# A change to a kernel

A Trainium2 kernel in raw Bass. Each change is traced through the code before it is run; then its result is given, and at the end why.

## The inputs

From the reference program:

~~~python
kernel_name = 'mk_lm_tower_d1_tok_ids2048_r4_0e961c'
~~~

The reference program's inputs, by name, type and shape:

~~~text
x: int32 [2, 1024]
L0_tok_emb_table: float32 [128, 512]
L0_tok_norm_weight: float32 [512]
L0_tok_proj_weight: float32 [512, 512]
L0_attn_wq: float32 [512, 512]
L0_attn_wk: float32 [512, 128]
L0_attn_wv: float32 [512, 128]
L0_attn_wo: float32 [512, 512]
L0_ffn_w_gate: float32 [2048, 512]
L0_ffn_w_up: float32 [2048, 512]
L0_ffn_w_down: float32 [512, 2048]
~~~

## The kernel

This version passes the check below. Parts that the changes do not touch are left out, as marked.

~~~python
import concourse.bass as bass
from concourse import mybir
from contextlib import ExitStack
ALU = mybir.AluOpType
ACT = mybir.ActivationFunctionType
AX = mybir.AxisListType
F32 = mybir.dt.float32
# ... lines 8 to 14 stand in the diff
HID = 2048
TOK = B * SEQ
DC = D // P
HC = HID // P
TILES = TOK // P
BLK = 256
TPB = BLK // P
BLOCKS = TOK // BLK
# ... lines 23 to 28 left out
CH = 1024
NCH = 24
SHIFT = 3 * CH
# ... lines 32 to 35 left out
POOL_HALVES = tuple(i for i in range(FIRST_HALVES, NCH) if i % 2 == 0)
EPS_RMS, EPS_LN = 1e-6, 1e-5
# ... lines 38 to 43 stand in the diff
YT_SLOT = (12, 20)
FIRST_SLOTS = dict(wo=(19, 21), ln=(21, 21), xhat=(21, 21), xn=(22, 23), fetch=(21, 22), m=(23, 3))
# ... lines 46 to 54 stand in the diff
    ctx = ExitStack()
    with ctx:
# ... lines 57 to 60 left out
        wbuf = sb("ffn_weights", 2 * NCH * CH + SHIFT, F16)
        gated = sb("gated_split", 2 * HC * BLK, F16)
        gth, gtl = (gated[:, i * HC * BLK:(i + 1) * HC * BLK].rearrange("p (j n) -> p j n", j=HC) for i in (0, 1))
        Wo = sb("wo_split", 2 * DC * D, F16)
        Woh, Wol = (Wo[:, i * DC * D:(i + 1) * DC * D].rearrange("p (c n) -> p c n", c=DC) for i in (0, 1))
        act = sb("xnT_and_h1", 2 * 4096 + 4 * 1024, F16)
        xTh, xTl = ([act[:, b * 2048 + i * 1024:b * 2048 + (i + 1) * 1024].rearrange("p (c n) -> p c n", c=DC)
# ... lines 68 to 80 left out
        ident = sb("ident", P, F32)
# ... lines 82 to 87 left out
        ag, g2, th = ([agth[:, (2 * i + j) * BLK:(2 * i + j + 1) * BLK] for j in (0, 1)] for i in (0, 1, 2))
# ... lines 89 to 91 left out
        sc = sb("scales", 64, F32)
        pm = sb("part_max", 64, F32)
        idx = sb("indices", 3 * TILES, I32)
        idx_x, idx_l, idx_g = (idx[:, i * TILES:(i + 1) * TILES] for i in range(3))
# ... lines 96 to 99 left out
        def half(i, h):
            return wbuf[:, i * 2 * CH + h * CH:i * 2 * CH + (h + 1) * CH]
        def gu_w(j, up, c, h):
            return half(j, h)[:, up * 512 + c * P:up * 512 + (c + 1) * P]
        def dn_w(j, h):
            return half(16 + j // 2, h)[:, (j % 2) * D:(j % 2 + 1) * D]
        outs = [wbuf[:, NCH * 2 * CH + i * 1024:NCH * 2 * CH + (i + 1) * 1024].bitcast(F32) for i in range(2)]
        g32 = gated[:, :].bitcast(F32)
        t_proj = g32[:, 0:2048].rearrange("p (k n) -> p k n", k=DC)
        t_projc = g32[:, 2048:4096].rearrange("p (k n) -> p k n", k=DC)
        L0 = g32[:, 0:4096]
        a32 = act[:, :].bitcast(F32)
        t_w = a32[:, 0:3072].rearrange("p (k n) -> p k n", k=DC)
# ... lines 113 to 118 stand in the diff
        t_row = WT[:, 0:3072]
        t_q = WT[:, 0:2048]
# ... lines 121 to 132 left out
        t_junk = raw_pair(9).bitcast(F16)
        t_sq = raw_pair(8).bitcast(F16)
        t_diag32 = agth[:, 0:P]
# ... lines 136 to 145 left out
        t_xl = q0f[:, 1250:1266]
        t_xg = q0f[:, 1266:1282]
        t_ri = q0f[:, 1282:1298].bitcast(I32)
        t_rhi = q0f[:, 1298:1314].bitcast(I32)
        t_rlo = q0f[:, 1314:1330].bitcast(I32)
# ... lines 151 to 153 left out
        ps = ctx.enter_context(nc.psum_tensor("banks", [P, 8 * 512], F32))
        bank = [ps[:, i * 512:(i + 1) * 512] for i in range(8)]
        bank16 = [b.bitcast(F16) for b in bank]
        f_bank = bank[0:3]
        b_Q, b_S, b_PV, b_tail = bank16[3], bank[4:6], bank[6], bank[7]
        def tail(t):
            return f_bank[0] if t == 0 else b_tail
        x_in, emb_in, embT_in, nw_in, w_in, wo_in = (sem(n) for n in ("x_in", "emb_in", "embT_in", "nw_in", "wqkv_in", "wo_in"))
        proj_in = [sem(f"proj{i}_in") for i in range(DC)]
        ffn_in = [sem(f"ffn_pair{i}_in") for i in range(12)]
# ... lines 164 to 172 stand in the diff
        rows_in, mL_in, mG_in = ([sem(f"{n}{k}_in") for k in range(TPB)] for n in ("token_rows", "local_max", "group_max"))
        m_rdy, mstep = sem("m_ready"), sem("m_step")
# ... lines 175 to 186 left out
        s_q, s_k, s_v, s_wo, s_g, s_u, s_d = (col(8 + i) for i in range(7))
        r_q, r_k, r_v = (col(16 + i) for i in range(3))
        c_exp, c_vo, c_tanh, c_gu, c_out, c_a = (col(20 + i) for i in range(6))
        POWQ, POWV, POWWO, POWG, POWD = 40, 42, 43, 44, 47
        def pw(i):
            return sc[:, i:i + 1]
        block = ctx.enter_context(nc.Block())
        @block.sync
        def _(sp):
            sp.dma_start(idx_x, x_col).then_inc(x_in, 16)
            sp.dma_start(e_embT.rearrange("p (k u) -> p k u", k=DC), embT).then_inc(embT_in, 16)
            sp.dma_start(t_nw, nw).then_inc(nw_in, 16)
            for k in range(DC):
                sp.dma_start(t_proj[:, k, :], projT[k * P:(k + 1) * P, :]).then_inc(proj_in[k], 16)
            sp.dma_start(e_emb, emb).then_inc(emb_in, 16)
            sp.dma_start(t_w, wqkv).then_inc(w_in, 16)
            def load_pair(i):
                sp.dma_start(raw_pair(i), ffn_w[i]).then_inc(ffn_in[i], 16)
# ... lines 205 to 214 stand in the diff
            for i in range(8):
                load_pair(i)
            write_table(0)
            for k in range(TPB):
                for landed in (rows_in[k], mL_in[k], mG_in[k]):
                    sp.wait_ge(landed, 16)
            sp.wait_ge(tab["gu_sq"], 16)
            load_pair(8)
            load_pair(9)
            sp.wait_ge(tab["seen_mm"], 1)
            load_pair(10)
            sp.wait_ge(tab["wo_lo"], 1)
            load_pair(11)
            write_table(1)
            for t in range(TILES):
                sp.wait_ge(fin_rdy, t + 1)
                sp.dma_start(out[t * P:(t + 1) * P, :], outs[t % 2]).then_inc(stored[t % 2], 16)
            for k in range(TPB):
                sp.wait_ge(stored[k], 16 * BLOCKS)
        @block.gpsimd
        def _(pool):
            g = nc.gpsimd
# ... lines 237 to 242 stand in the diff
            pool.wait_ge(consts, 3)
            g.affine_select(out=t_tri[:, 0:512], in_=t_tri[:, 0:512], compare_op=ALU.is_ge, fill=0.0, base=0,
# ... lines 245 to 247 left out
            g.affine_select(out=ident[:, :], in_=ident[:, :], compare_op=ALU.not_equal, fill=1.0, base=0,
                            pattern=[[-1, P]], channel_multiplier=1).then_inc(consts, 1)
            g.memset(t_q, 0.0).then_inc(tab["zeroed"], 1)
            g.memset(t_kst, 0.0)
            kst = t_kst.rearrange("p (g c) -> p g c", g=KV)
            g.memset(Va3[:, :, 2 * HD:PVW], 1.0).then_inc(tab["zeroed"], 1)
            pool.wait_ge(tab["zeroed"], 2)
            g.memset(kst[:, :, MROW:MROW + 2], ONE_K).then_inc(tab["zeroed"], 1)
            for kk in (KstA[:, :], KstB[:, :], *KbA):
                g.memset(kk, 0.0)
# ... lines 258 to 265 stand in the diff
                    pool.wait_ge(h1_rdy, t - TPB + 1)
# ... lines 267 to 292 stand in the diff
                pool.wait_ge(ffn_in[i // 2], 16)
                if i == 16:
                    pool.wait_ge(tab["dn_scaled"], 1)
# ... lines 296 to 298 left out
            def phase(n, att, ffn, m):
                at = FIRST_SLOTS if n == 0 else LATER_SLOTS
                for s in range(SLOTS):
                    if ffn and 1 <= s <= HC:
# ... lines 303 to 305 left out
                        g.tensor_tensor(gtl[:, j, :], g2[j % 2], gth[:, j, :], ALU.subtract).then_inc(gt_lo, 1)
                    if att and 1 <= s <= UPB:
                        V = n * UPB + s - 1
                        pool.wait_ge(wt_hi, V + 1)
                        g.tensor_tensor(WTl[V % RING], E[V % RING][:, :], WTh[V % RING], ALU.subtract).then_inc(wt_lo, 1)
                    if att and 5 <= s < UPB + 5 and s % 2 == 1:
# ... lines 312 to 319 left out
                        g.tensor_tensor(yv, pv[:, :, 0:HD], pv[:, :, HD:2 * HD], ALU.add).then_inc(num_rdy, 1)
# ... lines 321 to 325 left out
                    for k in range(TPB):
                        t = n * TPB + k
                        if att and s == at["fetch"][k] and t + TPB < TILES:
                            if t + TPB == TILES // B:
                                pool.wait_ge(g_out[1], 16)
                                for i in range(4):
                                    pool.wait_ge(l_out[1][i], 16)
                            fetch_rows(t + TPB)
                            fetch_max(t + TPB)
                    if n == 1:
# ... lines 336 to 344 stand in the diff
            phase(BLOCKS, False, True, BLOCKS - 1)
        @block.scalar
        def _(actq):
            a = nc.scalar
            for k in range(DC):
                actq.wait_ge(proj_in[k], 16)
                a.activation(t_junk[:, 512 * k:512 * (k + 1)], t_proj[:, k, :], ACT.Copy, scale=-1.0 / D,
                             accum_out=t_pmean[:, k:k + 1]).then_inc(tab["pmean"], 1)
            actq.wait_ge(emb_in, 16)
            a.activation(t_junk[:, 2048:2560], e_emb, ACT.Square, accum_out=st[:, 0:1]).then_inc(tab["ssq"], 1)
            for i in range(4):
                actq.wait_ge(tab["counts"], i + 1)
                a.activation(cT[:, i * 512:(i + 1) * 512], bank[i], ACT.Copy, scale=C_UP).then_inc(tab["counts_ev"], 1)
# ... lines 358 to 365 stand in the diff
                actq.wait_ge(ffn_in[i], 16)
                src = raw_pair(i).rearrange("p (c m n) -> p m c n", c=2, m=2)
                for m in range(2):
                    u = 2 * i + m
                    if u >= 2:
                        actq.wait_ge(tab["gu_sq"], u - 1)
# ... lines 372 to 378 stand in the diff
            actq.wait_ge(tab["cols"], 1)
            actq.wait_ge(tab["zeroed"], 4)
            kv3 = bank[6][:, 0:256].rearrange("p (i g d) -> p i g d", i=2, d=HD)
            for c in (0, 2):
                a.activation(kst[:, :, c, :], kv3[:, 0], ACT.Copy, scale=r_k).then_inc(tab["kh"], 1)
            a.activation(Va3[:, :, 0:HD], kv3[:, 1], ACT.Copy, scale=r_v).then_inc(tab["vh"], 1)
            qt = t_q.rearrange("p (h c d) -> p h c d", h=HEADS, d=HD)
            actq.wait_ge(tab["qm"], 1)
            q3 = bank[7].rearrange("p (h d) -> p h d", d=HD)
            for c in (0, 1):
                a.activation(qt[:, :, c, :], q3, ACT.Copy, scale=r_q).then_inc(tab["qh"], 1)
# ... lines 390 to 395 stand in the diff
            a.activation(t_QT[:, 0:1024], bank16[6], ACT.Copy).then_inc(tab["qT_ev"], 1)
            actq.wait_ge(tab["scaled"], 1)
            a.activation(Wo[:, 0:DC * D], t_wo, ACT.Copy, scale=s_wo).then_inc(tab["wo_hi"], 1)
            actq.wait_ge(tab["kn"], 1)
            a.activation(KstA[0:64, :], bank16[5][0:64, :], ACT.Copy).then_inc(tab["kn_ev"], 1)
            actq.wait_ge(tab["kn_ev"], 1)
            a.activation(KstB[64:128, :], bank16[5][64:128, :], ACT.Copy).then_inc(tab["kn_ev"], 1)
            for i in range(2, 5):
                squares(i)
            for i in range(5, 8):
                squares(i)
            def split_high(i):
                actq.wait_ge(ffn_in[i // 2], 16)
                if i == 0:
                    actq.wait_ge(tab["gu_scaled"], 1)
                    for b in range(B):
                        actq.wait_ge(g_out[b], 16)
                if i == 16:
                    actq.wait_ge(tab["dn_scaled"], 1)
                if i >= 2:
                    actq.wait_ge(split_lo, i - 1)
                last = a.activation(half(i, 0)[:, 0:512], raw(i)[:, 0:512], ACT.Copy, scale=s_g if i < 16 else s_d)
                if i not in POOL_HALVES:
                    last = a.activation(half(i, 0)[:, 512:1024], raw(i)[:, 512:1024], ACT.Copy, scale=s_u if i < 16 else s_d)
                last.then_inc(split_hi, 1)
            def phase(n, att, ffn, m):
                at = FIRST_SLOTS if n == 0 else LATER_SLOTS
                for s in range(SLOTS):
                    if ffn and 1 <= s <= HC:
                        j = s - 1
                        i = m * HC + j
                        actq.wait_ge(gu_rdy, i + 1)
                        if i > 1:
                            actq.wait_ge(a_rdy, i - 1)
                        a.activation(th[j % 2], f_bank[j % 3][:, 0:BLK], ACT.Tanh, scale=c_tanh).then_inc(th_rdy, 1)
                    if att and s < UPB:
                        V = n * UPB + s
                        actq.wait_ge(scores, V + 1)
                        if V >= RING:
                            actq.wait_ge(wt_lo, V - RING + 1)
                        a.activation(E[V % RING][:, :], b_S[V % 2], ACT.Exp, scale=c_exp).then_inc(exp_done, 1)
                    if ffn and 1 <= s <= HC:
                        j = s - 1
                        actq.wait_ge(g2_rdy, m * HC + j + 1)
                        a.activation(gth[:, j, :], g2[j % 2], ACT.Copy).then_inc(gt_hi, 1)
                    if att and 1 <= s <= UPB:
                        V = n * UPB + s - 1
                        actq.wait_ge(w_rdy, V + 1)
                        if V >= RING:
                            actq.wait_ge(pv_rdy, V - RING + 1)
                        a.activation(WTh[V % RING], E[V % RING][:, :], ACT.Copy).then_inc(wt_hi, 1)
                    if att and 4 <= s < UPB + 4 and s % 2 == 0:
                        i = (s - 4) // 2
                        k, gp = divmod(i, 4)
                        actq.wait_ge(pv_rdy, n * UPB + 2 * i + 2)
                        t = n * TPB + k
                        if gp == 0 and t >= TPB:
                            actq.wait_ge(y_rdy, t - TPB + 1)
                        w = 2 * REP * PVW
                        a.activation(PVs[k][:, gp * w:(gp + 1) * w], b_PV[:, 0:w], ACT.Copy).then_inc(pv_ev, 1)
                    for k in range(TPB):
                        t = n * TPB + k
                        if att and s == YT_SLOT[k]:
                            actq.wait_ge(yt_rdy, t + 1)
                            if t > 0:
                                actq.wait_ge(wo_rdy, t)
                            a.activation(yT[:, 0:D], tail(t), ACT.Copy).then_inc(yt_hi, 1)
                        if att and s == at["xn"][k]:
                            actq.wait_ge(xt_rdy, t + 1)
                            if t == 0:
                                actq.wait_ge(tab["groups"], 2)
                                for i in range(4):
                                    actq.wait_ge(l_out[1][i], 16)
                            if n >= 2:
                                actq.wait_ge(gu_rdy, (n - 1) * HC)
                            a.activation(xTh[n % 2][:, :, k * P:(k + 1) * P], tail(t).rearrange("p (c n) -> p c n", c=DC),
                                         ACT.Copy, scale=X_UP).then_inc(xt_hi, 1)
# ... lines 473 to 483 left out
        def _(dve):
            v = nc.vector
            steps = [0]
            def link(ins):
                steps[0] += 1
                ins.then_inc(vstep, 1)
                dve.wait_ge(vstep, steps[0])
            def rsqrt(half_x, y0, tmp):
                link(v.tensor_scalar(tmp.bitcast(I32), half_x.bitcast(I32), 1, None, ALU.logical_shift_right))
                link(v.tensor_scalar(y0.bitcast(I32), tmp.bitcast(I32), -1.0, RSQRT_MAGIC, ALU.mult, ALU.add))
                for _ in range(NEWTON):
                    link(v.scalar_tensor_tensor(tmp, y0, y0, half_x, ALU.mult, ALU.mult))
                    link(v.scalar_tensor_tensor(y0, tmp, 1.5, y0, ALU.subtract, ALU.mult))
            def rsqrt_pair(half_x, y0, tmp):
                for k in range(2):
                    last = v.tensor_scalar(tmp[k].bitcast(I32), half_x[k].bitcast(I32), 1, None, ALU.logical_shift_right)
                link(last)
                for k in range(2):
                    last = v.tensor_scalar(y0[k].bitcast(I32), tmp[k].bitcast(I32), -1.0, RSQRT_MAGIC, ALU.mult, ALU.add)
                link(last)
                for _ in range(NEWTON):
                    for k in range(2):
                        last = v.scalar_tensor_tensor(tmp[k], y0[k], y0[k], half_x[k], ALU.mult, ALU.mult)
                    link(last)
# ... lines 508 to 521 stand in the diff
                link(v.tensor_scalar(d.bitcast(I32), d.bitcast(I32), 0x7F800000, None, ALU.bitwise_and))
                link(v.reciprocal(sc[:, 60:60 + n], d))
            dve.wait_ge(x_in, 16)
            link(v.tensor_copy(t_xc, idx_x))
            dve.wait_ge(consts, 3)
            v.tensor_tensor(t_on.rearrange("p (t u) -> p t u", t=TILES),
                            t_iota_r.unsqueeze(1).broadcast_to([P, TILES, VOCAB]),
                            t_xc.unsqueeze(2).broadcast_to([P, TILES, VOCAB]), ALU.is_equal).then_inc(tab["onehot"], 1)
            dve.wait_ge(embT_in, 16)
            dve.wait_ge(nw_in, 16)
            v.tensor_tensor(t_eT, t_eT, t_nw.unsqueeze(2).broadcast_to([P, DC, VOCAB]), ALU.mult).then_inc(tab["eT"], 1)
            for k in range(DC):
                dve.wait_ge(tab["pmean"], k + 1)
                v.tensor_scalar(t_projc[:, k, :], t_proj[:, k, :], t_pmean[:, k:k + 1], None, ALU.add).then_inc(tab["projc"], 1)
            link(v.tensor_scalar(t_u256, t_u256, -1.0 / 256.0, None, ALU.mult))
            v.tensor_scalar(t_xg, t_xc, 8.0, None, ALU.mult)
            dve.wait_ge(consts, 6)
            v.tensor_scalar(t_uneg, id16[:, :], t_u256, None, ALU.mult)
# ... lines 540 to 548 stand in the diff
            for b in range(B):
                last = v.tensor_scalar(t_diag[:, b * P:(b + 1) * P], id16[:, :], t_rank[:, b:b + 1], None, ALU.mult)
            link(last)
            v.tensor_scalar(st[:, 25:26], t_u256, 1.0, None, ALU.mult).then_inc(tab["diag"], 1)
            dve.wait_ge(tab["p"], 1)
            link(v.bn_stats(st[:, 8:14], bank[4]))
            link(v.bn_aggr(st[:, 14:16], st[:, 8:14]))
            mean, var = st[:, 14:15], st[:, 15:16]
            v.tensor_scalar(st[:, 20:21], var, 0.5, None, ALU.mult)
            link(v.scalar_tensor_tensor(st[:, 16:17], mean, mean, var, ALU.mult, ALU.add))
# ... lines 559 to 574 stand in the diff
            link(last)
# ... lines 576 to 597 stand in the diff
                o = (1 - b) * 1024
                dve.wait_ge(tab["kb"], b + 1)
                v.tensor_copy(KbA[b][0:64, :], ps[0:64, o:o + 1024]).then_inc(tab["kb_ev"], 1)
                v.tensor_copy(KbB[b][64:128, :], ps[64:128, o:o + 1024]).then_inc(tab["kb_ev"], 1)
            key_table(0)
# ... lines 603 to 611 stand in the diff
                dve.wait_ge(tab["s_tab"], b + 1)
                v.tensor_copy(L[:, 0], S[:, 0]).then_inc(tab["scan"], 1)
# ... lines 614 to 621 stand in the diff
                link(v.memset(G[:, 0, :], NEG))
                dve.wait_ge(tab["scan"], 16 * b + 16)
                for j in range(1, 8):
                    last = v.tensor_tensor(G[:, j, :], G[:, j - 1, :], L[:, 15, j - 1, :], ALU.max)
# ... lines 626 to 654 stand in the diff
                if i in POOL_HALVES:
                    dve.wait_ge(split_hi_up, POOL_HALVES.index(i) + 1)
                if i > 0:
                    dve.wait_ge(split_lo, i)
                if i < 16:
                    v.scalar_tensor_tensor(half(i, 1)[:, 0:512], raw(i)[:, 0:512], s_g, half(i, 0)[:, 0:512],
                                           ALU.mult, ALU.subtract)
                    v.scalar_tensor_tensor(half(i, 1)[:, 512:1024], raw(i)[:, 512:1024], s_u, half(i, 0)[:, 512:1024],
                                           ALU.mult, ALU.subtract).then_inc(split_lo, 1)
                else:
                    v.scalar_tensor_tensor(half(i, 1), raw(i), s_d, half(i, 0), ALU.mult, ALU.subtract).then_inc(split_lo, 1)
            def place_max(t):
# ... lines 667 to 677 left out
                v.scalar_tensor_tensor(at[:, :, :, MROW + 1], mm, -1.0 / ONE_K, at[:, :, :, MROW], ALU.mult,
                                       ALU.subtract).then_inc(m_rdy, 1)
# ... lines 680 to 685 left out
            def store_rows(t):
# ... lines 687 to 690 left out
                v.scalar_tensor_tensor(outs[k], f_bank[1 + k], c_out, h1[t % 4], ALU.mult, ALU.add).then_inc(fin_rdy, 1)
            def phase(n, att, ffn, m):
                at = FIRST_SLOTS if n == 0 else LATER_SLOTS
                for s in range(SLOTS):
# ... lines 695 to 698 left out
                    if ffn and 1 <= s <= HC:
# ... lines 700 to 702 left out
                        v.scalar_tensor_tensor(ag[j % 2], th[j % 2], 1.0, f_bank[j % 3][:, 0:BLK], ALU.add,
                                               ALU.mult).then_inc(a_rdy, 1)
# ... lines 705 to 711 stand in the diff
                        t = n * TPB + s // UPT
# ... lines 713 to 716 left out
                    if att and 5 <= s < UPB + 5 and s % 2 == 1:
# ... lines 718 to 723 left out
                        v.reciprocal(rden[k][:, 8 * i:8 * i + 8], PVs[k][:, i * w:(i + 1) * w]
                                     .rearrange("p (h c) -> p h c", c=PVW)[:, :, 2 * HD]).then_inc(rd_rdy, 1)
                    for k in range(TPB):
                        t = n * TPB + k
                        if att and s == YT_SLOT[k]:
                            dve.wait_ge(yt_hi, t + 1)
                            v.tensor_tensor(yT[:, D:2 * D], tail(t), yT[:, 0:D], ALU.subtract).then_inc(yt_lo, 1)
                        if att and s == at["ln"][k]:
                            dve.wait_ge(wo_rdy, t + 1)
                            if t == 0:
                                for i in range(4):
                                    dve.wait_ge(l_out[1][i], 16)
                            if t >= 4:
                                dve.wait_ge(fin_rdy, t - 3)
                            v.scalar_tensor_tensor(h1[t % 4], tail(t), c_vo, h0g[k], ALU.mult, ALU.add).then_inc(h1_rdy, 1)
# ... lines 739 to 748 left out
                        if att and s == at["xn"][k]:
                            dve.wait_ge(xt_hi, t + 1)
                            v.scalar_tensor_tensor(xTl[n % 2][:, :, k * P:(k + 1) * P], tail(t).rearrange("p (c n) -> p c n", c=DC),
                                                   X_UP, xTh[n % 2][:, :, k * P:(k + 1) * P], ALU.mult, ALU.subtract).then_inc(xt_lo, 1)
# ... lines 753 to 763 left out
                    if n == 1:
                        for i in SPLIT_NEXT.get(s - 1, ()):
# ... lines 766 to 772 stand in the diff
                    if n == 0 and s == DN_SCALE_SLOT:
# ... lines 774 to 780 left out
            store_rows(TILES - 1)
        @block.tensor
        def _(pe):
            t = nc.tensor
            on = t_on.rearrange("p (t u) -> p t u", t=TILES)
# ... lines 786 to 788 left out
            for q in range(4):
                b, top = divmod(q, 2)
                for e in range(4 * (top + 1)):
                    src = on[:, b * per + e, :]
# ... lines 793 to 799 left out
            for k in range(DC):
                pe.wait_ge(proj_in[k], 16)
                last = t.matmul(bank[4], t_eT[:, k, :], t_proj[:, k, :], start=k == 0, stop=k == DC - 1)
            last.then_inc(tab["p"], 1)
            for m in range(DC):
                for k in range(DC):
                    if m == 0:
                        pe.wait_ge(tab["projc"], k + 1)
                    last = t.matmul(bank[5][:, m * P:(m + 1) * P], t_projc[:, k, m * P:(m + 1) * P], t_eT[:, k, :],
                                    start=k == 0, stop=k == DC - 1)
# ... lines 810 to 815 stand in the diff
            pe.wait_ge(tab["diag"], 1)
            for b in range(B):
                o = bank[0][:, b * P:(b + 1) * P]
# ... lines 819 to 821 left out
            pe.wait_ge(w_in, 16)
            pe.wait_ge(tab["pcT_ev"], 1)
# ... lines 824 to 829 stand in the diff
            pe.wait_ge(tab["kl"], 1)
# ... lines 831 to 834 left out
            def key_tables(b):
                for g in range(KV):
                    o = ps[:, (1 - b) * 1024 + g * P:(1 - b) * 1024 + (g + 1) * P]
                    for a in range(2):
                        last = t.matmul(o[a * STK:(a + 1) * STK], t_kst[:, g * STK:(g + 1) * STK], t_perm[:, b * P:(b + 1) * P],
# ... lines 840 to 847 stand in the diff
                    last = t.transpose(bank16[6 + i][:, p * P:(p + 1) * P], t_q[:, (8 * i + p) * P:(8 * i + p + 1) * P], id16[:, :])
                last.then_inc(tab["qT"], 1)
            pe.wait_ge(tab["index"], 1)
# ... lines 851 to 862 left out
            pe.wait_ge(tab["h0"], 1)
# ... lines 864 to 869 left out
            pe.wait_ge(tab["scan"], 16)
            for q in range(8):
# ... lines 872 to 877 stand in the diff
                if V > 0:
# ... lines 879 to 905 left out
            def phase(n, att, ffn, m):
                at = FIRST_SLOTS if n == 0 else LATER_SLOTS
                for s in range(SLOTS):
# ... lines 909 to 914 left out
                    for k in range(TPB):
# ... lines 916 to 923 left out
                        if att and s == at["wo"][k]:
                            pe.wait_ge(yt_lo, tl + 1)
                            if tl == 0:
                                pe.wait_ge(tab["wo_lo"], 1)
                            for c in range(DC):
                                yh, yl = (yT[:, i * D + c * P:i * D + (c + 1) * P] for i in (0, 1))
                                t.matmul(tail(tl), yh, Woh[:, c, :], start=c == 0, stop=False)
                                t.matmul(tail(tl), yh, Wol[:, c, :], start=False, stop=False)
                                last = t.matmul(tail(tl), yl, Woh[:, c, :], start=False, stop=c == DC - 1)
                            last.then_inc(wo_rdy, 1)
                        if att and s == at["xn"][k]:
                            pe.wait_ge(xn_rdy, tl + 1)
                            for c in range(DC):
                                last = t.transpose(tail(tl)[:, c * P:(c + 1) * P], xn[:, c * P:(c + 1) * P], ident[:, :])
# ... lines 938 to 944 stand in the diff
                        for u in range(*GRAM[s]):
# ... lines 946 to 948 left out
                            last = t.matmul(f_bank[2][:, 0:P], w, w, start=u == 0, stop=u == 63)
                        if s == max(GRAM):
                            last.then_inc(tab["gram"], 1)
                    if ffn and s < HC:
                        i = m * HC + s
                        if s == 0:
                            pe.wait_ge(xt_lo, m * TPB + TPB)
# ... lines 956 to 962 stand in the diff
                            pe.wait_ge(g2_rdy, i - 2)
                        if m == 0:
                            pe.wait_ge(split_lo, s + 1)
                        for up in range(2):
                            o = f_bank[s % 3][:, up * BLK:(up + 1) * BLK]
                            for c in range(DC):
# ... lines 969 to 971 left out
                                last = t.matmul(o, wl, xTh[m % 2][:, c, :], start=False, stop=c == DC - 1)
# ... lines 973 to 1031 left out
~~~

## The check

Each version is built for the chip and then run in the instruction-level simulator with its race detector on. The run must end, and the outputs must be finite and agree with the reference within bounds. A version can fail by a data race, a semaphore race, a deadlock, NaN or inf, wrong values, a read of memory that it has not written, or a refusal by the build. The simulator fills memory that was never written with NaN and refuses most reads of bytes that still belong to an earlier tile.

## Change 1, to the kernel above

~~~diff
--- before.py
+++ after.py
@@ -8,7 +8,6 @@
 F16 = mybir.dt.float16
 I32 = mybir.dt.int32
 U32 = mybir.dt.uint32
-ABSMAX = bass.bass_isa.ReduceOp.max
 P = 128
 B, SEQ, VOCAB, D = 2, 1024, 128, 512
 HEADS, KV, HD = 32, 8, 16
@@ -38,6 +37,7 @@
 NEG = -3.0e38
 X_UP = 2.0 ** 11
 C_UP = 32.0
+QKV_UP = 512.0
 ONE_K = 2.0 ** 14
 SEEN_MAX = 1.5
 TINY = 1e-30
@@ -46,9 +46,11 @@
 LATER_SLOTS = dict(wo=(13, 21), ln=(14, 21), xhat=(15, 21), xn=(16, 23), fetch=(18, 22), m=(22, 3))
 SPLIT_FIRST = {17: (0,), 19: (1, 2), 22: (3, 4)}
 SPLIT_NEXT = {**{s: (s + 5,) for s in range(17)}, 17: (22, 23)}
-FILL = {0: 3, 1: 3, 2: 3, 3: 2, 4: 2, 5: 2, 19: 4, 20: 4, 21: 8, 22: 8}
+FILL = {2: 3, 3: 2, 4: 2, 5: 2, 19: 4, 20: 4, 21: 8, 22: 8}
 GRAM = {s: (6 * (s - 6), min(64, 6 * (s - 5))) for s in range(6, 17)}
-DN_BOUND_SLOT, DN_RED_SLOT, DN_SCALE_SLOT = 18, 20, 22
+DN_BOUND_SLOT, DN_SUM_SLOT, DN_SCALE_SLOT = 18, 20, 22
+GU_SCALE_SLOT, GROUPS_SLOT = 1, 3
+PIECES = ((0, 5), (5, 10), (10, 14), (14, 16))
 RSQRT_MAGIC = float(0x5F3759DF - (1 << 22) - (1 << 31))
 NEWTON = 3
 def lm_block(nc, x_col, embT, emb, nw, projT, wqkv, wo, ffn_w, out, tok_tab, l_tab0, l_tab1, g_tab0, g_tab1):
@@ -113,6 +115,7 @@
         L1 = a32[:, 0:4096]
         t_wo = raw_pair(11)
         gpre = wbuf[:, 0:1024].bitcast(F32)
+        ones32 = act[:, 8192:8192 + 2 * P].bitcast(F32)
         e_emb, e_embT, e_pcT = (E[i][:, :] for i in range(3))
         t_eT = e_embT.rearrange("p (k u) -> p k u", k=DC)
         t_pcT = e_pcT.rearrange("p (k u) -> p k u", k=DC)
@@ -164,9 +167,10 @@
         consts, vstep = sem("consts"), sem("vector_step")
         tab = {n: sem("tab_" + n) for n in (
             "onehot", "counts", "counts_ev", "ssq", "pmean", "projc", "eT", "p", "pcT", "pcT_ev", "kv", "qm", "cols",
-            "h0", "kh", "vh", "kl", "vl", "qh", "qlow", "zeroed", "bounds", "reduced", "scaled", "wo_hi", "wo_lo", "nseen", "diag",
+            "h0", "kh", "vh", "kl", "vl", "qh", "qlow", "zeroed", "ones", "qkv_sq", "qkv_sum", "wo_sq", "wo_sum", "scaled",
+            "wo_hi", "wo_lo", "nseen", "diag",
             "key", "perm", "seen_mm", "index", "kn", "kn_ev", "kb", "kb_ev", "qT", "qT_ev", "s_tab", "scan", "groups",
-            "gu_sq", "gu_max", "gu_red", "gu_scaled", "gram", "dn_max", "dn_red", "dn_scaled", "xidx")}
+            "gu_sq", "gu_sum", "gu_scaled", "gram", "dn_diag", "dn_sum", "dn_scaled")}
         tok_out, g_out = sem("token_table_written"), [sem(f"group_table{b}_written") for b in range(2)]
         l_out = [[sem(f"local_table{b}_{i}_written") for i in range(4)] for b in range(2)]
         split_hi, split_hi_up, split_lo = sem("split_hi"), sem("split_hi_up"), sem("split_lo")
@@ -205,10 +209,9 @@
             def write_table(b):
                 l_dram = (l_tab0, l_tab1)[b].rearrange("(x r) h -> x (r h)", x=P)
                 g_dram = (g_tab0, g_tab1)[b].rearrange("(x j) h -> x (j h)", x=P)
-                for i in range(4):
-                    sp.wait_ge(tab["scan"], 16 * b + 4 * i + 4)
-                    sp.dma_start(l_dram[:, i * 1024:(i + 1) * 1024],
-                                 (L0, L1)[b][:, i * 1024:(i + 1) * 1024]).then_inc(l_out[b][i], 16)
+                for i, (lo, hi) in enumerate(PIECES):
+                    sp.wait_ge(tab["scan"], 16 * b + hi)
+                    sp.dma_start(l_dram[:, lo * 256:hi * 256], (L0, L1)[b][:, lo * 256:hi * 256]).then_inc(l_out[b][i], 16)
                 sp.wait_ge(tab["groups"], b + 1)
                 sp.dma_start(g_dram, gpre[:, b * 256:(b + 1) * 256]).then_inc(g_out[b], 16)
             sp.dma_start(t_wo, wo).then_inc(wo_in, 16)
@@ -237,6 +240,7 @@
             g.iota(t_iota_r, [[1, P]], base=0, channel_multiplier=0, allow_small_or_imprecise_dtypes=True)
             g.iota(t_u256, [[1, 1]], base=0, channel_multiplier=1, allow_small_or_imprecise_dtypes=True).then_inc(consts, 1)
             g.memset(t_tri, 1.0)
+            g.memset(ones32, 1.0).then_inc(tab["ones"], 1)
             g.memset(ident[:, :], 0.0)
             g.memset(id16[:, :], 0.0).then_inc(consts, 1)
             g.memset(t_one1, 1.0).then_inc(consts, 1)
@@ -258,8 +262,6 @@
             for kk in KbB:
                 last = g.memset(kk, 0.0)
             last.then_inc(tab["zeroed"], 1)
-            pool.wait_ge(tab["bounds"], 3)
-            g.partition_all_reduce(pm[:, 36:40], pm[:, 32:36], P, ABSMAX).then_inc(tab["reduced"], 1)
             def fetch_rows(t):
                 k = t % TPB
                 if t >= TPB:
@@ -267,26 +269,30 @@
                 g.indirect_dma_start(out=QG[k][:, :].bitcast(F32), out_offset=None, in_=tok_tab,
                                      in_offset=bass.IndirectOffsetOnAxis(ap=idx_x[:, t:t + 1].bitcast(U32), axis=0)
                                      ).then_inc(rows_in[k], 16)
-            def fetch_max(t):
+            def fetch_local(t):
                 k = t % TPB
-                if t >= TPB:
-                    pool.wait_ge(m_rdy, t - TPB + 1)
                 g.indirect_dma_start(out=mL[k][:, :], out_offset=None, in_=(l_tab0, l_tab1)[t * P // SEQ],
                                      in_offset=bass.IndirectOffsetOnAxis(ap=idx_l[:, t:t + 1].bitcast(U32), axis=0)
                                      ).then_inc(mL_in[k], 16)
+            def fetch_group(t):
+                k = t % TPB
                 g.indirect_dma_start(out=mG[k][:, :], out_offset=None, in_=(g_tab0, g_tab1)[t * P // SEQ],
                                      in_offset=bass.IndirectOffsetOnAxis(ap=idx_g[:, t:t + 1].bitcast(U32), axis=0)
                                      ).then_inc(mG_in[k], 16)
-            pool.wait_ge(tab["gu_max"], 1)
-            g.partition_all_reduce(pm[:, 44:46], pm[:, 40:42], P, ABSMAX).then_inc(tab["gu_red"], 1)
+            def fetch_max(t):
+                pool.wait_ge(m_rdy, t - TPB + 1)
+                fetch_local(t)
+                fetch_group(t)
             pool.wait_ge(tok_out, 16)
             pool.wait_ge(tab["index"], 1)
             fetch_rows(0)
             for i in range(4):
                 pool.wait_ge(l_out[0][i], 16)
+            fetch_local(0)
             pool.wait_ge(g_out[0], 16)
-            fetch_max(0)
-            fetch_max(1)
+            fetch_group(0)
+            fetch_local(1)
+            fetch_group(1)
             pool.wait_ge(tab["s_tab"], 2)
             fetch_rows(1)
             def split_high(i):
@@ -336,9 +342,6 @@
                         for i in SPLIT_NEXT.get(s, ()):
                             if i in POOL_HALVES:
                                 split_high(i)
-                    if n == 0 and s == DN_RED_SLOT:
-                        pool.wait_ge(tab["dn_max"], 1)
-                        g.partition_all_reduce(pm[:, 51:52], pm[:, 50:51], P, ABSMAX).then_inc(tab["dn_red"], 1)
             phase(0, True, False, 0)
             for n in range(1, BLOCKS):
                 phase(n, True, True, n - 1)
@@ -358,8 +361,10 @@
                 a.activation(t_seen[:, i * 512:(i + 1) * 512], bank[i], ACT.Sign,
                              accum_out=t_nseen[:, i:i + 1]).then_inc(tab["nseen"], 1)
             actq.wait_ge(w_in, 16)
-            a.activation(t_junk[:, 2560:3072].rearrange("p (k n) -> p k n", k=DC), t_w[:, :, 128:256], ACT.Square,
-                         accum_out=pm[:, 34:35]).then_inc(tab["bounds"], 1)
+            for i, (lo, hi) in enumerate(((256, 768), (0, 128), (128, 256))):
+                a.activation((act[:, 8448:8448 + 2048], t_junk[:, 2560:3072], t_junk[:, 3072:3584])[i]
+                             .rearrange("p (k n) -> p k n", k=DC), t_w[:, :, lo:hi], ACT.Square,
+                             accum_out=pm[:, 32 + i:33 + i]).then_inc(tab["qkv_sq"], 1)
             actq.wait_ge(tab["pcT"], 1)
             a.activation(e_pcT, bank[5], ACT.Copy).then_inc(tab["pcT_ev"], 1)
             def squares(i):
@@ -372,7 +377,7 @@
                     a.activation(t_sq[:, (2 + u % 2) * CH:(3 + u % 2) * CH].rearrange("p (c n) -> p c n", c=2), src[:, m],
                                  ACT.Square, accum_out=pm[:, u:u + 1]).then_inc(tab["gu_sq"], 1)
             actq.wait_ge(wo_in, 16)
-            a.activation(t_sq[:, 0:2 * CH], t_wo, ACT.Square, accum_out=pm[:, 35:36]).then_inc(tab["bounds"], 1)
+            a.activation(t_sq[:, 0:2 * CH], t_wo, ACT.Square, accum_out=pm[:, 35:36]).then_inc(tab["wo_sq"], 1)
             squares(0)
             kst = t_kst.rearrange("p (g c d) -> p g c d", g=KV, d=HD)
             actq.wait_ge(tab["kv"], 1)
@@ -390,6 +395,7 @@
             a.activation(t_h0, bank[4], ACT.Copy, scale=c_a).then_inc(tab["h0"], 1)
             squares(1)
             actq.wait_ge(tab["h0"], 1)
+            actq.wait_ge(tab["qh"], 2)
             actq.wait_ge(tab["qlow"], 1)
             a.dma_start(tok_tab, t_row.bitcast(F32)).then_inc(tok_out, 16)
             actq.wait_ge(tab["qT"], 1)
@@ -508,14 +514,9 @@
                     for k in range(2):
                         last = v.scalar_tensor_tensor(y0[k], tmp[k], 1.5, y0[k], ALU.subtract, ALU.mult)
                     link(last)
-            def powers(dst, src, n):
-                link(v.tensor_scalar(sc[:, 52:52 + n], pm[:, src:src + n], TINY, None, ALU.max))
-                link(v.tensor_scalar(sc[:, dst:dst + n].bitcast(I32), sc[:, 52:52 + n].bitcast(I32),
-                                     0x7F800000, None, ALU.bitwise_and))
-                link(v.reciprocal(sc[:, 56:56 + n], sc[:, dst:dst + n]))
-            def root_powers(dst, src, n):
+            def root_powers(dst, bound, n):
                 d = sc[:, dst:dst + n]
-                link(v.tensor_scalar(sc[:, 52:52 + n], pm[:, src:src + n], TINY, None, ALU.max))
+                link(v.tensor_scalar(sc[:, 52:52 + n], bound, TINY, None, ALU.max))
                 link(v.tensor_scalar(d.bitcast(I32), sc[:, 52:52 + n].bitcast(I32), 1, 0x7FC00000,
                                      ALU.logical_shift_right, ALU.bitwise_and))
                 link(v.tensor_scalar(d.bitcast(I32), d.bitcast(I32), float(127 << 22), None, ALU.add))
@@ -540,9 +541,6 @@
             link(v.tensor_scalar(t_xl, t_xc, 128.0, None, ALU.mult))
             dve.wait_ge(tab["ssq"], 1)
             link(v.tensor_scalar(st[:, 2:3], st[:, 0:1], 0.5 * EPS_RMS / D, 0.5 * EPS_RMS * EPS_RMS, ALU.mult, ALU.add))
-            dve.wait_ge(w_in, 16)
-            v.tensor_reduce(pm[:, 32:33], t_w[:, :, 256:768], AX.XY, ALU.max, apply_absolute_value=True)
-            v.tensor_reduce(pm[:, 33:34], t_w[:, :, 0:128], AX.XY, ALU.max, apply_absolute_value=True).then_inc(tab["bounds"], 1)
             dve.wait_ge(tab["nseen"], 4)
             link(v.tensor_reduce(t_rank, t_nseen.rearrange("p (b c) -> p b c", b=B), AX.X, ALU.add))
             v.tensor_scalar(t_key, t_rank, t_u256, None, ALU.add)
@@ -559,16 +557,18 @@
             link(v.tensor_scalar(st[:, 17:18], st[:, 16:17], 0.5, st[:, 2:3], ALU.mult, ALU.add))
             link(v.scalar_tensor_tensor(st[:, 21:22], st[:, 17:18], EPS_LN, st[:, 20:21], ALU.mult, ALU.add))
             rsqrt_pair((st[:, 17:18], st[:, 21:22]), (c_a, st[:, 24:25]), (st[:, 19:20], st[:, 23:24]))
-            dve.wait_ge(tab["reduced"], 1)
-            powers(POWQ, 36, 2)
-            root_powers(POWV, 38, 2)
-            v.tensor_scalar(sc[:, 8:10], sc[:, 56:58], 4.0, None, ALU.mult)
-            v.tensor_scalar(s_wo, sc[:, 61:62], 2.0 ** 14, None, ALU.mult)
-            link(v.tensor_scalar(s_v, sc[:, 60:61], 32.0, None, ALU.mult))
+            dve.wait_ge(tab["qkv_sum"], 1)
+            root_powers(POWQ, bank[2][:, 0:3], 3)
+            link(v.tensor_scalar(sc[:, 8:11], sc[:, 60:63], QKV_UP, None, ALU.mult))
             v.tensor_scalar(sc[:, 16:19], sc[:, 8:11], st[:, 24:25], None, ALU.mult).then_inc(tab["cols"], 1)
-            v.tensor_scalar(c_exp, pw(POWQ), pw(POWQ + 1), 2.0 ** -6, ALU.mult, ALU.mult)
-            v.tensor_scalar(c_vo, pw(POWV), pw(POWWO), 2.0 ** -19, ALU.mult, ALU.mult).then_inc(tab["scaled"], 1)
-            dve.wait_ge(tab["cols"], 1)
+            v.tensor_scalar(c_exp, pw(POWQ), pw(POWQ + 1), 0.25 / QKV_UP ** 2, ALU.mult, ALU.mult)
+            dve.wait_ge(tab["seen_mm"], 1)
+            link(v.tensor_scalar(t_ri, bank[1][:, 0:TILES], 1.0, None, ALU.subtract))
+            v.tensor_scalar(t_rhi, t_ri, 4, None, ALU.logical_shift_right)
+            link(v.tensor_scalar(t_rlo, t_ri, 15, 3, ALU.bitwise_and, ALU.logical_shift_left))
+            v.tensor_tensor(idx_g, t_rhi, t_xg, ALU.add)
+            link(v.tensor_tensor(t_xl, t_rlo, t_xl, ALU.add))
+            v.tensor_tensor(idx_l, t_rhi, t_xl, ALU.add).then_inc(tab["index"], 1)
             dve.wait_ge(tab["key"], 1)
             for b in range(B):
                 last = v.tensor_scalar(t_cmp[:, b * P:(b + 1) * P], bank[0][:, b * P:(b + 1) * P], t_key[:, b:b + 1], None, ALU.is_gt)
@@ -576,22 +576,19 @@
             link(v.tensor_reduce(t_rank, t_cmp.rearrange("p (b u) -> p b u", b=B), AX.X, ALU.add))
             for b in range(B):
                 v.tensor_scalar(t_perm[:, b * P:(b + 1) * P], t_iota_r, t_rank[:, b:b + 1], None, ALU.is_equal).then_inc(tab["perm"], 1)
-            dve.wait_ge(tab["seen_mm"], 1)
-            link(v.tensor_scalar(t_ri, bank[1][:, 0:TILES], 1.0, None, ALU.subtract))
-            v.tensor_scalar(t_rhi, t_ri, 4, None, ALU.logical_shift_right)
-            link(v.tensor_scalar(t_rlo, t_ri, 15, 3, ALU.bitwise_and, ALU.logical_shift_left))
-            v.tensor_tensor(idx_g, t_rhi, t_xg, ALU.add)
-            link(v.tensor_tensor(t_xl, t_rlo, t_xl, ALU.add))
-            v.tensor_tensor(idx_l, t_rhi, t_xl, ALU.add).then_inc(tab["index"], 1)
             kst = t_kst.rearrange("p (g c d) -> p g c d", g=KV, d=HD)
             kv3 = bank[6][:, 0:256].rearrange("p (i g d) -> p i g d", i=2, d=HD)
             dve.wait_ge(tab["kh"], 2)
             dve.wait_ge(tab["vh"], 1)
             v.scalar_tensor_tensor(kst[:, :, 1, :], kv3[:, 0], r_k, kst[:, :, 0, :], ALU.mult, ALU.subtract).then_inc(tab["kl"], 1)
             v.scalar_tensor_tensor(Va3[:, :, HD:2 * HD], kv3[:, 1], r_v, Va3[:, :, 0:HD], ALU.mult, ALU.subtract).then_inc(tab["vl"], 1)
+            dve.wait_ge(tab["wo_sum"], 1)
+            root_powers(POWWO, bank[2][:, 64:65], 1)
+            v.tensor_scalar(s_wo, sc[:, 60:61], 2.0 ** 14, None, ALU.mult)
+            v.tensor_scalar(c_vo, pw(POWV), pw(POWWO), 2.0 ** -14 / QKV_UP, ALU.mult, ALU.mult).then_inc(tab["scaled"], 1)
             qt = t_q.rearrange("p (h c d) -> p h c d", h=HEADS, d=HD)
             q3 = bank[7].rearrange("p (h d) -> p h d", d=HD)
-            dve.wait_ge(tab["qh"], 2)
+            dve.wait_ge(tab["qh"], 1)
             v.scalar_tensor_tensor(qt[:, :, 2, :], q3, r_q, qt[:, :, 0, :], ALU.mult, ALU.subtract).then_inc(tab["qlow"], 1)
             dve.wait_ge(tab["zeroed"], 4)
             def key_table(b):
@@ -603,9 +600,6 @@
             dve.wait_ge(tab["qT"], 2)
             v.tensor_copy(t_QT[:, 1024:2048], bank16[7]).then_inc(tab["qT_ev"], 1)
             key_table(1)
-            dve.wait_ge(tab["wo_hi"], 1)
-            v.scalar_tensor_tensor(Wo[:, DC * D:2 * DC * D], t_wo, s_wo, Wo[:, 0:DC * D], ALU.mult,
-                                   ALU.subtract).then_inc(tab["wo_lo"], 1)
             def scan(b):
                 L = (L0, L1)[b].rearrange("p (i j h) -> p i j h", i=16, j=8)
                 S = ps[:, :].rearrange("p (h j i) -> p i j h", h=HEADS, j=8)
@@ -614,8 +608,6 @@
                 for i in range(1, 16):
                     dve.wait_ge(tab["scan"], 16 * b + i)
                     v.tensor_tensor(L[:, i], S[:, i], L[:, i - 1], ALU.max).then_inc(tab["scan"], 1)
-                    if b == 1 and i == 6:
-                        weight_scales()
             def prefix_groups(b):
                 L = (L0, L1)[b].rearrange("p (i j h) -> p i j h", i=16, j=8)
                 G = gpre[:, b * 256:(b + 1) * 256].rearrange("p (j h) -> p j h", j=8)
@@ -626,29 +618,30 @@
                     if j < 7:
                         link(last)
                 last.then_inc(tab["groups"], 1)
-            def weight_bounds():
-                dve.wait_ge(tab["gu_sq"], 16)
-                v.tensor_reduce(pm[:, 40:42], pm[:, 0:16].rearrange("p (i m) -> p m i", m=2), AX.X,
-                                ALU.max).then_inc(tab["gu_max"], 1)
+            def wo_low():
+                dve.wait_ge(tab["wo_hi"], 1)
+                v.scalar_tensor_tensor(Wo[:, DC * D:2 * DC * D], t_wo, s_wo, Wo[:, 0:DC * D], ALU.mult,
+                                       ALU.subtract).then_inc(tab["wo_lo"], 1)
             def weight_scales():
-                dve.wait_ge(tab["gu_red"], 1)
-                root_powers(POWG, 44, 2)
+                dve.wait_ge(tab["gu_sum"], 1)
+                link(v.tensor_reduce(pm[:, 44:46], f_bank[1][:, 0:16].rearrange("p (i m) -> p m i", m=2), AX.X, ALU.max))
+                root_powers(POWG, pm[:, 44:46], 2)
                 v.tensor_scalar(sc[:, 12:14], sc[:, 60:62], 2.0 ** 14, None, ALU.mult)
                 v.tensor_scalar(c_tanh, pw(POWG), 2.0 ** -26, None, ALU.mult)
                 v.tensor_scalar(c_gu, pw(POWG), pw(POWG + 1), None, ALU.mult).then_inc(tab["gu_scaled"], 1)
                 dve.wait_ge(tab["gu_scaled"], 1)
             def down_bound():
                 dve.wait_ge(tab["gram"], 1)
-                link(v.tensor_tensor(t_diag32, f_bank[2][:, 0:P], ident[:, :], ALU.mult))
-                v.tensor_reduce(pm[:, 50:51], t_diag32, AX.X, ALU.max).then_inc(tab["dn_max"], 1)
+                v.tensor_tensor(t_diag32, f_bank[2][:, 0:P], ident[:, :], ALU.mult).then_inc(tab["dn_diag"], 1)
             def down_scale():
-                dve.wait_ge(tab["dn_red"], 1)
-                root_powers(POWD, 51, 1)
+                dve.wait_ge(tab["dn_sum"], 1)
+                link(v.tensor_reduce(pm[:, 50:51], f_bank[2][:, P:2 * P], AX.X, ALU.max))
+                root_powers(POWD, pm[:, 50:51], 1)
                 v.tensor_scalar(s_d, sc[:, 60:61], 2.0 ** 14, None, ALU.mult)
-                v.tensor_scalar(c_out, c_gu, pw(POWD), 2.0 ** -11, ALU.mult, ALU.mult).then_inc(tab["dn_scaled"], 1)
+                v.tensor_scalar(c_out, c_gu, pw(POWD), 2.0 ** -18, ALU.mult, ALU.mult).then_inc(tab["dn_scaled"], 1)
             scan(0)
             prefix_groups(0)
-            weight_bounds()
+            wo_low()
             scan(1)
             def split_low(i):
                 dve.wait_ge(split_hi, i + 1)
@@ -705,7 +698,7 @@
                         dve.wait_ge(a_rdy, i + 1)
                         if i > 1:
                             dve.wait_ge(gt_lo, i - 1)
-                        v.scalar_tensor_tensor(g2[j % 2], f_bank[j % 3][:, BLK:2 * BLK], 2.0 ** -54, ag[j % 2],
+                        v.scalar_tensor_tensor(g2[j % 2], f_bank[j % 3][:, BLK:2 * BLK], 2.0 ** -47, ag[j % 2],
                                                ALU.mult, ALU.mult).then_inc(g2_rdy, 1)
                     if att and s < UPB:
                         V = n * UPB + s
@@ -766,7 +759,9 @@
                             split_low(i)
                     if n == 0 and s == 0:
                         place_max(1)
-                    if n == 0 and s == 2:
+                    if n == 0 and s == GU_SCALE_SLOT:
+                        weight_scales()
+                    if n == 0 and s == GROUPS_SLOT:
                         prefix_groups(1)
                     if n == 0 and s == DN_BOUND_SLOT:
                         down_bound()
@@ -810,6 +805,9 @@
             last.then_inc(tab["pcT"], 1)
             pe.wait_ge(tab["counts_ev"], 4)
             pe.wait_ge(tab["nseen"], 4)
+            pe.wait_ge(tab["qkv_sq"], 3)
+            pe.wait_ge(tab["ones"], 1)
+            t.matmul(bank[2][:, 0:3], ones32, pm[:, 32:35], start=True, stop=True).then_inc(tab["qkv_sum"], 1)
             for tl in range(TILES):
                 last = t.matmul(bank[1][:, tl:tl + 1], t_seen[:, tl * P:(tl + 1) * P], t_one1, start=True, stop=True)
             last.then_inc(tab["seen_mm"], 1)
@@ -824,6 +822,9 @@
             for m in range(DC):
                 last = t.matmul(bank[6][:, 0:256], t_pcT[:, m, :], t_w[:, m, 0:256], start=m == 0, stop=m == DC - 1)
             last.then_inc(tab["kv"], 1)
+            pe.wait_ge(tab["wo_sq"], 1)
+            pe.wait_ge(tab["cols"], 1)
+            t.matmul(bank[2][:, 64:65], ones32, pm[:, 35:36], start=True, stop=True).then_inc(tab["wo_sum"], 1)
             for m in range(DC):
                 last = t.matmul(bank[7], t_pcT[:, m, :], t_w[:, m, 256:768], start=m == 0, stop=m == DC - 1)
             last.then_inc(tab["qm"], 1)
@@ -840,8 +841,10 @@
                                         start=True, stop=True)
                 last.then_inc(tab["kb"], 1)
             pe.wait_ge(tab["perm"], 2)
+            pe.wait_ge(tab["scaled"], 1)
             key_tables(0)
             pe.wait_ge(tab["vl"], 1)
+            pe.wait_ge(tab["qh"], 2)
             pe.wait_ge(tab["qlow"], 1)
             for i in range(2):
                 for p in range(8):
@@ -872,6 +875,8 @@
                 last = score_bank(1, q)
             last.then_inc(tab["s_tab"], 1)
             pe.wait_ge(tab["scan"], 32)
+            pe.wait_ge(tab["gu_sq"], 16)
+            t.matmul(f_bank[1][:, 0:16], ones32, pm[:, 0:16], start=True, stop=True).then_inc(tab["gu_sum"], 1)
             def turn(V):
                 tl, gr = divmod(V, UPT)
                 pe.wait_ge(m_rdy, tl + 1)
@@ -938,7 +943,12 @@
                             last.then_inc(xt_rdy, 1)
                     if att and s == 23 and n + 1 < BLOCKS:
                         turn((n + 1) * UPB)
+                    if n == 0 and s == DN_SUM_SLOT:
+                        pe.wait_ge(tab["dn_diag"], 1)
+                        t.matmul(f_bank[2][:, P:2 * P], ones32, t_diag32, start=True, stop=True).then_inc(tab["dn_sum"], 1)
                     if n == 0:
+                        if s == GU_SCALE_SLOT + 1:
+                            pe.wait_ge(tab["gu_scaled"], 1)
                         for _ in range(FILL.get(s, 0)):
                             t.matmul(f_bank[1], id16[:, :], cT[:, 0:512], start=True, stop=True)
                     if n == 0 and s in GRAM:
@@ -956,7 +966,7 @@
                             if m > 0:
                                 pe.wait_ge(g2_rdy, i)
                         if s == 2 and m == 0:
-                            pe.wait_ge(tab["dn_max"], 1)
+                            pe.wait_ge(tab["dn_scaled"], 1)
                         if s in (1, 2) and m > 0:
                             pe.wait_ge(fin_rdy, (m - 1) * TPB + s)
                         if s >= 3:
~~~

### Trace

1. Hunks in order.
 - Constants: `ABSMAX` leaves, `QKV_UP = 512` arrives, `FILL` loses slots 0 and 1, and slot names and `PIECES` arrive.
 - `ones32 = act[:, 8192:8448]` viewed as F32 [128,128].
 - Semaphores: `bounds`, `reduced`, `gu_max`, `gu_red`, `dn_max`, `dn_red`, `xidx` leave. `ones`, `qkv_sq`, `qkv_sum`, `wo_sq`, `wo_sum`, `gu_sum`, `dn_diag`, `dn_sum` arrive.
 - SP: table pieces of 5, 5, 4, 2 scan rows.
 - Pool: memset of `ones32`; three all-reduces removed; `fetch_local(0)` now ahead of the `g_out[0]` wait.
 - ACT: three Square sums into pm[32:35]; wo sum into pm[35]; own wait `qh` 2.
 - DVE: `root_powers` reads a bound directly; index block moves up; wo scale separate; `qh` wait 2 becomes 1; `wo_lo` and weight scales move; 2^-54/2^-11 become 2^-47/2^-18.
 - PE: four matmuls with ones (bank 2 columns 0:3 and 64, bank 1 columns 0:16, bank 2 columns 128:256) and new waits.

2. Sizes. `act` holds 12288 F16; `ones32` takes 8192:8448 and the Square output 8448:10496. `t_w` is F16 0:6144 and `L1` 0:8192, so neither overlaps. The Square view is 4 x 512 = 2048, matching `t_w[:, :, 256:768]`. The others are 4 x 128 = 512, and `t_junk[3072:3584]` stays within raw_pair(9), whose refill waits for `gu_sq` 16, later on ACT.

3. Is `ones32` intact at its last read? The reads are `qkv_sum`, `wo_sum`, `gu_sum`, and `dn_sum` in phase 0 slot 20. PE waits `ones` first. If anything else owns 8192 onward, it is in left-out lines 68-80. If it were `h1[0]`, the DVE write at slot 21 waits `wo_rdy` 1, from PE slot 19, and all `l_out[1][i]`, and nothing printed orders it after the slot-20 matmul. The printed code has `h1` at t = 0 wait for all `l_out[1][i]`, which fits `h1` inside L1 (below 8192), with xT in 0:4096 and h1 in 4096:8192. The location stays unseen and no fault can be charged.

4. QKV chain. ACT waits `w_in`, then three Squares increment `qkv_sq` to 3. PE waits `counts_ev` 4, `nseen` 4, `qkv_sq` 3, then writes bank 2 after ACT's last read of it. DVE waits `qkv_sum` and reads 0:3, all written. pm 32, 33, 34 are q, k, v; destinations 40, 41, 42 agree with `POWQ`, `POWQ + 1`, `POWV`. DVE lost its own `w_in` wait, but `qkv_sum` carries it before scan(1) overwrites `t_w`.

5. The wo chain. `wo_sum` waits `wo_sq` 1 and `cols` 1; `cols` follows DVE's linked read of bank 2. DVE reads column 64 and then raises `scaled`. `key_tables(0)` writes ps 1024:2048, banks 2 and 3, and now has `pe.wait_ge(tab["scaled"], 1)`. That closes overwrite and bank conflict together.

6. Does that cycle? PE order: qkv_sum, seen_mm, the diag product, kv, wo_sum, qm, kl wait, key_tables. DVE order: diag, p, qkv_sum, cols, index, key, perm, kl, vl, wo_sum, scaled, qlow. ACT does wo_sq before kh and vh, and qh after qm. Each wait points to something earlier; no cycle.

7. Index moved before perm. `t_ri` reads bank 1 after `seen_mm`. Pool's fetch_rows(0) into QG[0] waits `index`, now raised before the perm reads. It also waits `tok_out`; that DMA follows `qlow`, which follows perm on DVE. The lost cover is restored by `tok_out`.

8. `qh` 1. DVE's low part reads `qt[:, :, 0, :]`, written by ACT's first copy; increments come from one in-order engine, so 1 means c = 0. It writes slice 2 while ACT may write slice 1: disjoint. The consumers gained `qh` 2: PE before the transposes, ACT before the tok_tab DMA. PE's transposes into banks 6 and 7 also wait `qlow`.

9. Does step 8 leave a bank question? ACT's c = 1 copy and DVE's low part both read bank 7 with no order between them. The Trainium skill's PSUM page says two engines on one bank and quadrant at once collide, reads against reads included. The earlier wait for 2 excluded this. Whether they overlap depends on timing: before `qlow`, DVE runs the dependent wo-scale chain after `wo_sum`, which PE issues before `qm`, while ACT needs `qm`, so overlap is possible, not certain. Neither changes data, so a detector of conflicting writes sees nothing; one that counts read pairs would. This stays open as a risk.

10. Gate/up sums. PE waits `scan` 32 (16 increments per table; DVE's last read of all banks) and `gu_sq` 16, then writes bank 1 columns 0:16. DVE reads them in slot 1. FILL writes bank 1 from slot 2, after `pe.wait_ge(tab["gu_scaled"], 1)`. Slots 0 and 1 no longer fill. DVE's slot-1 block needs only work PE issued earlier.

11. Down sum. `dn_diag` follows the product into `t_diag32`; PE then writes bank 2 columns 128:256 from ones^T times the diagonal, so each partition holds all 128 diagonal values. DVE reduces over X, equal to the old cross-partition maximum. Phase 1 reuses bank 2 at s = 2, m = 0 after `dn_scaled`.

12. Tables and fetches. Piece (0,5) waits scan 5, (5,10) waits 10, then 14 and 16; rows of 256 columns sum to 4096. `fetch_max` is now called only with t >= 2, so `m_rdy` t - 1 is positive. prefix_groups(1) at slot 3 precedes the slot-17 split that waits `g_out[1]`.

13. Scales. q and k: 0.25/512^2 cancels 512 twice; old 4 x 4 with 2^-6 agrees. v and wo: 2^-14/512 cancels 2^14 x 512. FFN: 2^-47 x 2^-18 = 2^-65 equals 2^-54 x 2^-11. Range of g2: the normalised row has norm about 22.6, weights at most about 2 in root units; (2^25 x 45)^2 x 2 x 2^-47 is about 2^15, below the F16 limit. The largest k is about 22.6 x 1024 = 23000, also finite.

14. Moved `wo_lo`: it reads `t_wo` after `wo_hi`; load_pair(11) waits `wo_lo`, and PE's wo matmul waits it too. It stands before scan(1), so nothing in its producers waits on later DVE work.

15. Weighing. No certain fault is found; waits taken away are replaced at their consumers. The riskiest new accesses are `ones32` at slot 20, whose neighbour is unseen, and the shared read of bank 7. For bank 2, `cols` and `scaled` close the reuse. The forecast is a pass, with a race or bank conflict as the main alternative.

Verdict before the run: it passes the check (chance of passing: 66 in 100).

### Result

The version failed with a data race.

~~~text
PsumBankConflict: PSUM bank conflict (core 0): DVE READ(banks) and the earlier Activation READ(banks) both use PSUM bank 7, partitions 0-31, and nothing orders them: the earlier instruction is Activation instruction #25 and engine DVE is only synchronized with Activation instructions through #24.
Prior Instruction I-1313 : ACT Activation out=[dt.float16@weights_split_set+16:[[3072, 128], [64, 32], [1, 16]]] in=[dt.float32@banks_set+3584:[[4096, 128], [1, 512]], 0, dt.float32@scales_set+16:[[64, 128], [1, 1]], 0] func=ActivationFunctionType.Copy  update:S[tab_qh]++1
Current Instruction I-3212 : DVE TensorScalarPtr wait:S[tab_qh]>=1 out=[dt.float16@weights_split_set+32:[[3072, 128], [64, 32], [1, 16]]] in=[dt.float32@banks_set+3584:[[4096, 128], [1, 512]], dt.float32@scales_set+16:[[64, 128], [1, 1]], dt.float16@weights_split_set:[[3072, 128], [64, 32], [1, 16]]] op0=AluOpType.mult reverse0=False op1=AluOpType.subtract reverse1=False apply_transpose=False is_tensor_scalar_addr=False is_scalar_tensor_tensor=True is_tensor_tensor_scan=False negate_second_output=False  update:S[tab_qlow]++1
~~~

## Trying a fix

Step 9 of the trace already found this: Activation #25 is the `c = 1` copy, reading bank 7 through `q3`, while the DVE `qlow` instruction waits only `S[tab_qh]>=1`, which reaches #24. The lowered `qh` count set it off; the repair must order both reads, so DVE needs count 2.

~~~diff
--- before.py
+++ after.py
@@ -589,5 +589,5 @@
             qt = t_q.rearrange("p (h c d) -> p h c d", h=HEADS, d=HD)
             q3 = bank[7].rearrange("p (h d) -> p h d", d=HD)
-            dve.wait_ge(tab["qh"], 1)
+            dve.wait_ge(tab["qh"], 2)
             v.scalar_tensor_tensor(qt[:, :, 2, :], q3, r_q, qt[:, :, 0, :], ALU.mult, ALU.subtract).then_inc(tab["qlow"], 1)
             dve.wait_ge(tab["zeroed"], 4)
~~~

With count 2 both ACT copies out of bank 7 are finished before DVE reads it, so the reported pair is ordered. ACT needs only `qm` and its own earlier work between the two copies, so the wait adds no cycle. The other new bank reads are guarded by `cols`, `scaled`, `gu_scaled` and `dn_scaled`. The remaining risk is a fault hidden behind this one, chiefly the unseen neighbour of `ones32` at slot 20. Chance of passing: 80 in 100.

The patched version failed with a data race.

~~~text
RaceCondition: Single-core race (core 0)
WRITE(token_rows0) without proper synchronization with prior op READ(token_rows0) which is PE instruction #106, but this WRITE is only synchronized with PE instructions through #74. The current op is SDMA packets on SWDGE queue 0 (qPoolDynamic) engines 0,1,2,3,4,5,6,7,8,9,10,11,12,13,14,15 (#0 on engine 0).
Prior Instruction I-5724 :  PE Matmult out=[dt.float32@banks_set+264064:[[4096, 64], [1, 128]]] in=[dt.float16@token_rows0_set+2176:[[3072, 128], [1, 128]], dt.float16@token_rows1_set+1088:[[3072, 128], [1, 64]]] start_tensor_calc=True stop_tensor_calc=True tile_size=(128, 64) tile_position=(0, 64)  update:S[tab_kb]++1
[cut]
~~~

### A second try, on top of the first

The bank 7 fault is gone; another one that it hid now shows. The message's current op is the Pool queue's write of `token_rows0`, synchronized with PE only through #74. The prior op is PE #106, a `kb` matmul of `key_tables(0)` (output offset 264064 is partition 64, column 1024 + 7 * 128). It reads `token_rows0`, likely `t_perm`. The write fits `fetch_rows(0)`, which waits `tok_out` and `index`. `tok_out` follows `qlow`, which precedes DVE's `kb` wait, so neither covers these reads. Step 7 counted only the perm work on DVE. The change removed `pool.wait_ge(tab["gu_max"], 1)`, raised after `scan(0)` and `prefix_groups(0)`, which gave the cover. A repair must put Pool behind both key tables. `groups` 1 follows them on DVE at the old place; `kb` 1 would leave `key_tables(1)` open.

~~~diff
--- before.py
+++ after.py
@@ -284,4 +284,5 @@
                 fetch_local(t)
                 fetch_group(t)
+            pool.wait_ge(tab["groups"], 1)
             pool.wait_ge(tok_out, 16)
             pool.wait_ge(tab["index"], 1)
~~~

DVE raises `groups` 1 after `key_table(0)`, `key_table(1)` and all of `scan(0)`, whose waits on `kb` and `s_tab` carry the PE reads. The producers need only Pool's earlier `zeroed` and constant work, so no cycle appears. The second `groups` increment comes from the same engine after the first. The removed wait also carried `gu_sq` 16, which these fetches do not seem to need. A hidden race at `ones32` or another left-out alias stays possible. Chance of passing: 73 in 100.

The patched version passed the check.

The pass confirms that restoring the `qh` count and adding the `groups` wait suffice together; the patched version was not run on a chip. Both faults are cured. The `qh` count 2 takes back that part of the change, since the overlap of DVE's low part with the second copy was itself the fault. The `groups` wait gives more order than the key tables' reads need, because `fetch_rows(0)` now also waits for all of `scan(0)` and `prefix_groups(0)`. From the printed lines `kb` 2 before `fetch_rows(0)` orders both key tables. "likely `t_perm`" and the remark on `gu_sq` rest on left-out lines.

## Why change 1 failed

The rule comes from the Trainium skill's PSUM page: two engines may not use one bank and quadrant at the same time, read against read included. The checker asks whether anything orders the pair. In the kernel before, DVE's wait for `qh` 2 protected both reads of `q3`.

A chip would be harmed whenever the reads overlap, which can happen where DVE is already at its wait, since the first copy's completion then releases it as the second copy follows: the page reports `PSUM_COLLISION` and wrong data for colliding readers. On a chip this was not run.

The second fault falls under another rule: a DMA may overwrite bytes only after every earlier reader of them has finished, and a wait covers only what was ordered before the increment it counts. In the kernel before, Pool's wait for `gu_max` stood in front of `fetch_rows(0)` and gave that cover.

The trace in hindsight. Step 9 reached the exact pair, then left it open: "Neither changes data, so a detector of conflicting writes sees nothing; one that counts read pairs would." It did not decide which detector applies, although it had just cited the rule naming reads against reads, and the verdict went to a pass. The cited page also says colliding readers mostly get wrong data, so "Neither changes data" is no defence.

The same step weighed timing, "possible, not certain". The checker asks only for an order, and one counted increment against two reads gives none on any schedule.

Step 8 tested only SBUF slices and consumers, and its "disjoint" is right for `qt`, not for the shared source. Step 15's "waits taken away are replaced at their consumers" is therefore false.

Step 7's "The lost cover is restored by `tok_out`" holds for the cover that the move of `index` took away, but that was not all that Pool had lost. The step looked at DVE's perm work and left out PE's later reads in the key tables, so the second run makes step 15's sentence false here too. Removing the all-reduces also removed Pool's wait for `gu_max`, and no step asked what else that wait had ordered. Step 15 instead ranked an unseen neighbour of `ones32` among the riskiest accesses, and no run reported a fault there.

To carry over. When a change lowers a semaphore count so that one engine starts before the other's last instruction, compare the PSUM banks both of them use, not only the bytes written: two unordered accesses to one bank and quadrant by different engines are a conflict, even where both are reads. When it deletes a wait together with the work that needed it, look for every later access that the wait also held back.
